# A change to a kernel

A Trainium2 kernel in raw Bass. Each change is traced through the code before it is run; then its result is given, and at the end why.

## The inputs

From the reference program:

~~~python
kernel_name = 'mk_dlrm_tower_d1_rec_r8_602d09'
~~~

The reference program's inputs, by name, type and shape:

~~~text
dense_ctx: float32 [512, 16]
ids: int32 [512, 27]
tbl_0: float32 [125000, 128]
tbl_1: float32 [1000, 128]
tbl_2: float32 [12500, 128]
tbl_3: float32 [12500, 128]
tbl_4: float32 [1250, 128]
tbl_5: float32 [12500, 128]
tbl_6: float32 [12500, 128]
tbl_7: float32 [12500, 128]
tbl_8: float32 [1250, 128]
tbl_9: float32 [12500, 128]
tbl_10: float32 [12500, 128]
tbl_11: float32 [12500, 128]
tbl_12: float32 [1000, 128]
tbl_13: float32 [1000, 128]
tbl_14: float32 [1250, 128]
tbl_15: float32 [1000, 128]
tbl_16: float32 [12500, 128]
tbl_17: float32 [1000, 128]
tbl_18: float32 [1250, 128]
tbl_19: float32 [1000, 128]
tbl_20: float32 [1000, 128]
tbl_21: float32 [1000, 128]
tbl_22: float32 [1000, 128]
tbl_23: float32 [1000, 128]
tbl_24: float32 [1000, 128]
tbl_25: float32 [1000, 128]
tbl_26: float32 [1000, 128]
W_top1: float32 [367, 512]
b_top1: float32 [512]
W_top2: float32 [512, 256]
b_top2: float32 [256]
W_top3: float32 [256, 1]
~~~

## The kernel

This version passes the check below. Lines that stand in the diff are not repeated here, as marked.

~~~python
from contextlib import ExitStack
import numpy as np
import concourse.bass as bass
from concourse import mybir
P = 128
# ... lines 6 to 82 stand in the diff
        def sem(name):
# ... lines 84 to 184 stand in the diff
            sp.wait_ge(stored, 16)
        @block.gpsimd
        def _(pool):
# ... lines 188 to 200 stand in the diff
        @block.tensor
# ... lines 202 to 319 stand in the diff
                    layer2(*x)
                else:
# ... lines 322 to 518 stand in the diff
    for name in arrays:
# ... lines 520 to 526 stand in the diff
~~~

## The check

Each version is built for the chip and then run in the instruction-level simulator with its race detector on. The run must end, and the outputs must be finite and agree with the reference within bounds. A version can fail by a data race, a semaphore race, a deadlock, NaN or inf, wrong values, a read of memory that it has not written, or a refusal by the build. The simulator fills memory that was never written with NaN and refuses most reads of bytes that still belong to an earlier tile.

## Change 1, to the kernel above

~~~diff
--- before.py
+++ after.py
@@ -6,77 +6,48 @@
 T = 4
 B = T * P
 F = 27
-PAIRED = 24
-SLOTS = 32
+RING = F - 1
+HALF = RING // 2
+COLS = HALF + 1
 DENSE = 16
 H1, H2 = 512, 256
-HOT = 9
-WHOLE = 8
-FIRST = 1
+N1, N2 = H1 // P, H2 // P
+KT = 4
+LAST_K = 96
+HOT = 11
 CH = 8
-HR = 125
-BATCH = 2
-RING = 5
+PAIR = 2
+ONEHOTS = 6
+RAWS = 3
+SPLITS = 4
+PER = 4
+GB = 16
 WARM = 4
-RAWS = 4
-SPLITS = 2 * BATCH
-PER = 4
-WG = [[8, 8, 8, 8]] * (T - 1) + [[8, 12, 12]]
-TURNS = 2
-PITCH = 128
-KT = 3
-EXTRA = 2
-N1, N2 = H1 // P, H2 // P
 V = [125000, 1000, 12500, 12500, 1250, 12500, 12500, 12500, 1250, 12500, 12500, 12500, 1000,
      1000, 1250, 1000, 12500, 1000, 1250, 1000, 1000, 1000, 1000, 1000, 1000, 1000, 1000]
-HOT_F = [f for f in range(F) if V[f] == CH * HR][:HOT]
+ROWS = 1000
+HOT_F = [f for f in range(F) if V[f] == ROWS][:HOT]
 GAT_F = [f for f in range(F) if f not in HOT_F]
-SINGLE = F - PAIRED
-ORDER = GAT_F + HOT_F[WHOLE:] + HOT_F[SINGLE:WHOLE] + HOT_F[:SINGLE]
-NG = [len(GAT_F) + (HOT - WHOLE if t < FIRST else 0) for t in range(T)]
-GG = [[list(range(a, min(a + PER, n))) for a in range(0, n, PER)] for n in NG]
-BATCHES = [(list(range(a, min(a + BATCH, WHOLE))), 0, B) for a in range(0, WHOLE, BATCH)] + [
-    ([k], FIRST * P, B) for k in range(WHOLE, HOT)]
+ORDER = GAT_F + HOT_F
+NG = len(GAT_F)
+GG = [list(range(a, min(a + PER, NG))) for a in range(0, NG, PER)]
+PAIRS = [list(range(a, min(a + PAIR, HOT))) for a in range(0, HOT, PAIR)]
 F32 = mybir.dt.float32
 F32R = mybir.dt.float32r
 I32 = mybir.dt.int32
+I16 = mybir.dt.int16
 U32 = mybir.dt.uint32
 ALU = mybir.AluOpType
 ACT = mybir.ActivationFunctionType
-def parts(k):
-    return [(0, CH // 2), (CH // 2, CH)] if k < BATCH else [(0, CH)]
-def pieces(k, c):
-    if k < BATCH:
-        return (c // (CH // 2)) * BATCH + k + 1
-    return BATCH + k + 1
-def loads(b):
-    new = [k for k in BATCHES[b][0] if all(k not in x[0] for x in BATCHES[:b])]
-    return [(k,) + parts(k)[i] for i in range(len(parts(new[0]) if new else [])) for k in new]
-def onehot_place(b, c):
-    serial, n = [], 0
-    for x in range(b + 1):
-        share = 1 if x < WHOLE // BATCH else 2
-        serial += [n + y // share for y in range(CH)]
-        n = serial[-1] + 1
-    v = serial[CH * b + c]
-    before = [i for i, w in enumerate(serial) if w == v - RING]
-    share = 1 if b < WHOLE // BATCH else 2
-    return v % RING, (c % share) * B, before[-1] + 1 if before else 0
-def outputs(t):
-    last = max(b for b, (_, s0, s1) in enumerate(BATCHES) if s0 <= t * P < s1)
-    return sum(len(x[0]) for x in BATCHES[:last + 1])
 STEPS = """
-    hot 0 0, hot 0 1, turn 0 0, hot 1 0, turn 0 1, dense, hot 1 1, turn 0 2, hot 2 0, turn 0 3,
-    hot 2 1, turn 0 4, turn 1 0, hot 3 0, turn 1 1, hot 3 1, turn 1 2, hot 4 0,
-    dots 0 0, turn 1 3, dots 0 1, hot 4 1, dots 0 2, turn 1 4, dots 0 3, turn 2 0,
-    dots 1 0, turn 2 1, dots 1 1, l1 0,
-    dots 1 2, turn 2 2, dots 1 3, turn 2 3, turn 2 4, l2 0, dots 2 0, l3 0, dots 2 1,
-    turn 3 0, l1 1, dots 2 2, dots 2 3, turn 3 1, turn 3 2, l2 1,
-    l1 2, turn 3 3, turn 3 4, l3 1, dots 3 0, dots 3 1, dots 3 2, l2 2, l1 3, l3 2, l2 3, l3 3"""
+    hot 0 0, hot 0 1, turn 0 0, hot 1 0, hot 1 1, turn 0 1, hot 2 0, turn 0 2, hot 2 1, turn 0 3,
+    hot 3 0, turn 1 0, hot 3 1, turn 1 1, hot 4 0, hot 4 1, turn 1 2, hot 5 0, hot 5 1,
+    dots 0 0, dots 0 1, turn 1 3, l1 0, dots 1 0, dots 1 1, l2 0, l3 0, turn 2 0, l1 1, turn 2 1, l2 1, l3 1,
+    turn 2 2, turn 2 3, dots 2 0, dots 2 1, turn 3 0, l1 2, turn 3 1, l2 2, l3 2, turn 3 2, turn 3 3,
+    dots 3 0, dots 3 1, l1 3, l2 3, l3 3"""
 STEPS = [(x.split()[0], *map(int, x.split()[1:])) for x in STEPS.split(",")]
-def build(nc, ids, ids_hot, dense, tables, w1, w1_dense, b1, w2, b2, w3, consts, take_c, out):
-    turns = [x[1:] for x in STEPS if x[0] == "turn"]
-    dots = [x[1:] for x in STEPS if x[0] == "dots"]
+TURNS = [x[1:] for x in STEPS if x[0] == "turn"]
+def build(nc, ids, ids_hot, hot_rows, tables, dense, w1, w2, wb, consts, take_c, out):
     with ExitStack() as ctx:
         def sb(name, shape, dt=F32):
             return ctx.enter_context(nc.sbuf_tensor(name, shape, dt))
@@ -84,101 +55,70 @@
             return ctx.enter_context(nc.semaphore(name))
         ids_sb = sb("ids_sb", [P, T * F], I32)
         csb = sb("csb", [P, P + CH])
-        mask = sb("mask", [P, KT + EXTRA], I32)
+        mask = sb("mask", [P, HALF], I32)
         warm = sb("warm", [P, 512])
-        idsb = sb("idsb", [P, 2, BATCH * B], I32)
-        raw = sb("raw", [P, RAWS, CH, P])
-        hi = sb("hi", [P, SPLITS, CH, P], F32R)
-        lo = sb("lo", [P, SPLITS, CH, P], F32R)
-        onehot = sb("onehot", [P, RING, BATCH * B], F32R)
-        E = sb("E", [P, 2, max(NG), P])
-        eT = sb("eT", [P, B, SLOTS])
-        G = sb("G", [P, T, KT, P])
+        idsb = sb("idsb", [P, HOT, B], I16)
+        raw = sb("raw", [P, RAWS, CH * P])
+        hi = sb("hi", [P, SPLITS, CH * P], F32R)
+        lo = sb("lo", [P, SPLITS, CH * P], F32R)
+        onehot = sb("onehot", [P, ONEHOTS, PAIR * B], F32R)
+        E = sb("E", [P, T, NG, P])
+        eT = sb("eT", [P, B, F])
+        G = sb("G", [P, KT, B])
         w1_sb = sb("w1_sb", [P, KT, H1])
-        w1d = sb("w1d", [P, H1])
-        w1d_parts = sb("w1d_parts", [P, H1], F32R)
-        dense_parts = sb("dense_parts", [P, T, P], F32R)
         w2_sb = sb("w2_sb", [P, N1, H2])
-        wb = sb("wb", [P, N1 + 2 * N2])
-        dn = sb("dn", [P, T, DENSE])
-        dn4 = sb("dn4", [P, T, 4, 32])
-        h1 = sb("h1", [P, 2, N1, P])
-        h2 = sb("h2", [P, 2, N2, P])
+        wb_sb = sb("wb_sb", [P, 2 * N2])
+        h1 = sb("h1", [P, 2, H1])
+        h2 = sb("h2", [P, 2, H2])
         y = sb("y", [P, T])
         ident = csb[:, 0:P]
         ps = ctx.enter_context(nc.psum_tensor("ps", [P, 8, 512], F32))
-        TURN, MLP = 4, 6
+        TURN, DOTS, L1, L2 = 2, 4, 0, 1
         ids_in, const_in, dense_in, w_in = sem("ids_in"), sem("const_in"), sem("dense_in"), sem("w_in")
-        w1d_in = sem("w1d_in")
-        idsb_in = [sem(f"idsb_in{b}") for b in range(len(BATCHES))]
-        piece_in = [sem(f"piece_in{i}") for i in range(sum(len(loads(b)) for b in range(len(BATCHES))))]
-        gathered = {(t, g): sem(f"gathered{t}_{g}") for t in range(T) for g in range(len(GG[t]))}
-        warm_set = sem("warm_set")
+        idsb_in = [sem(f"idsb_in{b}") for b in range(len(PAIRS))]
+        raw_in = [sem(f"raw_in{k}") for k in range(HOT)]
+        gathered = {(t, g): sem(f"gathered{t}_{g}") for t in range(T) for g in range(len(GG))}
+        warm_set, G_zero = sem("warm_set"), sem("G_zero")
         hi_done, lo_done = sem("hi_done"), sem("lo_done")
-        onehot_done, onehot_used, hot_out = sem("onehot_done"), sem("onehot_used"), sem("hot_out")
+        onehot_done, onehot_used = sem("onehot_done"), sem("onehot_used")
+        hot_out = sem("hot_out")
         turn_done, turn_out = sem("turn_done"), sem("turn_out")
-        last_turn_out = sem("last_turn_out")
-        dn4_zero, dense_set, dense_turned = sem("dn4_zero"), sem("dense_set"), sem("dense_turned")
-        dense_hi, dense_lo, w1d_hi, w1d_lo = sem("dense_hi"), sem("dense_lo"), sem("w1d_hi"), sem("w1d_lo")
-        dots_done, base_out = sem("dots_done"), sem("base_out")
-        over_done, dots_out = sem("over_done"), sem("dots_out")
-        l1_done, l1_out_s, l1_out_v = sem("l1_done"), sem("l1_out_s"), sem("l1_out_v")
-        l2_done, l2_out_s, l2_out_v = sem("l2_done"), sem("l2_out_s"), sem("l2_out_v")
+        dots_done, base_out, dots_out = sem("dots_done"), sem("base_out"), sem("dots_out")
+        l1_done, l1_out = sem("l1_done"), sem("l1_out")
+        l2_done, l2_out = sem("l2_done"), sem("l2_out")
         l3_done, l3_out, stored = sem("l3_done"), sem("l3_out"), sem("stored")
         block = ctx.enter_context(nc.Block())
-        def window_bank(t, w):
-            return (3 if t == T - 1 else 2) * (w % 2)
-        def own(i, s, first, k, step=4):
-            t, w = dots[i]
-            bank = window_bank(t, w)
-            ng, g0 = WG[t][w], sum(WG[t][:w])
-            src = ps[32 * s:32 * s + 32, bank:bank + ng // 4, :].rearrange("p k c -> p (k c)")
-            src = src[:, 0:ng * PITCH].rearrange("p (g c) -> p g c", c=PITCH)
-            a = s * F + first
-            src = src[:, :, a:a + step * (k - 1) + 1:step].rearrange("p g k -> p k g")
-            return src, slice(4 * g0 + s, 4 * (g0 + ng), 4), ng
         def hot_bank(b, j):
-            return MLP + 1 if b == len(BATCHES) - 1 else (BATCH * b + j) % 4
-        def l1_bank(t, n):
-            return {T - 2: 2, T - 1: 3}.get(t, MLP) + n // 2
-        def l2_bank(t, n):
-            return (0 if t == T - 1 else MLP) + n
-        def l3_bank(t):
-            return 5 if t == T - 1 else MLP
+            return 4 * (b % 2) + j
+        def dots_bank(t):
+            return DOTS + 2 * (t % 2)
+        def spread(t, s, first, n):
+            b0 = dots_bank(t)
+            src = ps[32 * s:32 * s + F, b0:b0 + 2, 0:GB * F].rearrange("p b (g j) -> p j b g", j=F)
+            return src[:, first:first + 4 * (n - 1) + 1:4, :, :]
+        def place(t, s, m, n):
+            c0 = t * P + 32 * s
+            return G[32 * m:32 * m + F, 0:n, c0:c0 + 32].rearrange("p k (b g) -> p k b g", b=2)
         @block.sync
         def _(sp):
             sp.dma_start(ids_sb[:, :], ids).then_inc(ids_in, 16)
-            i = 0
-            for b, (ks, s0, s1) in enumerate(BATCHES):
-                def ids_of_batch():
-                    if b >= 2:
-                        sp.wait_ge(onehot_done, CH * (b - 1))
-                    a0, a1 = ks[0] * B + s0, ks[-1] * B + s1
-                    sp.dma_start(idsb[0:HR, b % 2, 0:a1 - a0],
-                                 ids_hot[:, a0:a1].to_broadcast([HR, a1 - a0])).then_inc(idsb_in[b], 16)
-                if b == 1:
-                    ids_of_batch()
-                for k, c0, c1 in loads(b):
+            sp.dma_start(raw[:, 0, :], hot_rows[:, 0, :]).then_inc(raw_in[0], 16)
+            sp.dma_start(idsb[:, 0:PAIR, :], ids_hot[:, 0:PAIR, :].to_broadcast([P, PAIR, B])).then_inc(idsb_in[0], 16)
+            sp.dma_start(raw[:, 1, :], hot_rows[:, 1, :]).then_inc(raw_in[1], 16)
+            for b in range(1, len(PAIRS)):
+                k0, k1 = PAIRS[b][0], PAIRS[b][-1] + 1
+                sp.dma_start(idsb[:, k0:k1, :],
+                             ids_hot[:, k0:k1, :].to_broadcast([P, k1 - k0, B])).then_inc(idsb_in[b], 16)
+                for k in PAIRS[b]:
                     if k >= RAWS:
-                        sp.wait_ge(lo_done, pieces(k - RAWS, CH - 1))
-                    sp.dma_start(raw[0:HR, k % RAWS, c0:c1, :],
-                                 tables[HOT_F[k]].rearrange("(p c) d -> p c d", c=CH)[:, c0:c1, :]
-                                 ).then_inc(piece_in[i], 16)
-                    i += 1
-                    if i == 1:
-                        ids_of_batch()
-                        sp.dma_start(csb[:, :], consts).then_inc(const_in, 16)
-                if b == 1:
-                    sp.dma_start(dn[:, :, :], dense.rearrange("(p t) f -> p t f", t=T)).then_inc(dense_in, 16)
-                if b >= 2:
-                    ids_of_batch()
+                        sp.wait_ge(lo_done, k - RAWS + 1)
+                    sp.dma_start(raw[:, k % RAWS, :], hot_rows[:, k, :]).then_inc(raw_in[k], 16)
                 if b == 2:
+                    sp.wait_ge(G_zero, 1)
+                    sp.dma_start(G[64:64 + DENSE + 1, KT - 1, :], dense).then_inc(dense_in, 16)
                     sp.dma_start(w1_sb[:, :, :], w1).then_inc(w_in, 16)
-                    sp.dma_start(w1d[:, :], w1_dense).then_inc(w1d_in, 16)
                     sp.dma_start(w2_sb[:, :, :], w2.rearrange("(k p) n -> p k n", p=P)).then_inc(w_in, 16)
-                    sp.dma_start(wb[:, 0:N1], b1).then_inc(w_in, 16)
-                    sp.dma_start(wb[:, N1:N1 + N2], b2).then_inc(w_in, 16)
-                    sp.dma_start(wb[:, N1 + N2:], w3).then_inc(w_in, 16)
+                    sp.dma_start(wb_sb[:, :], wb).then_inc(w_in, 16)
                     sp.dma_start(mask[:, :], take_c).then_inc(w_in, 16)
             sp.wait_ge(l3_out, T)
             sp.dma_start(out.rearrange("(p t) f -> p (t f)", t=T), y[:, :]).then_inc(stored, 16)
@@ -188,13 +128,11 @@
             pool.memset(warm[:, :], 0.0).then_inc(warm_set, 1)
             pool.wait_ge(ids_in, 16)
             for t in range(T):
-                for g, slots in enumerate(GG[t]):
-                    if t >= 2:
-                        pool.wait_ge(turn_done, turns.index((t - 2, g)) + 1)
+                for g, slots in enumerate(GG):
                     for slot in slots:
                         f = ORDER[slot]
                         pool.indirect_dma_start(
-                            out=E[:, t % 2, slot, :], out_offset=None, in_=tables[f],
+                            out=E[:, t, slot, :], out_offset=None, in_=tables[f],
                             in_offset=bass.IndirectOffsetOnAxis(
                                 ap=ids_sb[:, t * F + f:t * F + f + 1].bitcast(U32), axis=0),
                         ).then_inc(gathered[t, g], 16)
@@ -202,118 +140,81 @@
         def _(pe):
             def hot(b, half):
                 if half == 0 and b >= 2:
-                    pe.wait_ge(hot_out, BATCH * (b - 1))
+                    pe.wait_ge(hot_out, PAIR * (b - 1))
                 for c in range(half * CH // 2, (half + 1) * CH // 2):
                     u = CH * b + c
                     pe.wait_ge(onehot_done, u + 1)
-                    ks, s0, s1 = BATCHES[b]
-                    buffer, col, _ = onehot_place(b, c)
-                    for j, k in enumerate(ks):
-                        if c % (CH // 2) == 0:
-                            pe.wait_ge(hi_done, pieces(k, c))
-                            pe.wait_ge(lo_done, pieces(k, c))
-                        cols = onehot[0:HR, buffer, col + j * (s1 - s0):col + (j + 1) * (s1 - s0)]
-                        acc = ps[:, hot_bank(b, j), 0:s1 - s0]
-                        pe.matmul(acc, hi[0:HR, k % SPLITS, c, :], cols,
-                                  start=(c == 0), stop=False)
-                        mm = pe.matmul(acc, lo[0:HR, k % SPLITS, c, :], cols,
-                                       start=False, stop=(c == CH - 1))
+                    for j, k in enumerate(PAIRS[b]):
+                        if c == 0:
+                            pe.wait_ge(lo_done, k + 1)
+                        rows = slice(c * P, (c + 1) * P)
+                        cols = onehot[:, u % ONEHOTS, j * B:(j + 1) * B]
+                        acc = ps[:, hot_bank(b, j), :]
+                        pe.matmul(acc, hi[:, k % SPLITS, rows], cols, start=(c == 0), stop=False)
+                        mm = pe.matmul(acc, lo[:, k % SPLITS, rows], cols, start=False, stop=(c == CH - 1))
                     mm.then_inc(onehot_used, 1)
-            def turn_dense():
-                pe.wait_ge(dense_set, 1)
-                for t in range(T):
-                    mm = pe.transpose(ps[:, MLP, t * P:(t + 1) * P],
-                                      dn4[:, t, :, :].rearrange("p q f -> p (q f)"), ident)
-                mm.then_inc(dense_turned, 1)
             def turn(t, g):
-                i = turns.index((t, g))
-                pe.wait_ge(gathered[t, g], 16 * len(GG[t][g]))
-                if i >= TURNS:
-                    pe.wait_ge(turn_out, i - TURNS + 1)
-                for q, slot in enumerate(GG[t][g]):
-                    mm = pe.transpose(ps[:, TURN + i % TURNS, q * P:(q + 1) * P],
-                                      E[:, t % 2, slot, :], ident)
+                i = TURNS.index((t, g))
+                pe.wait_ge(gathered[t, g], 16 * len(GG[g]))
+                if i >= 2:
+                    pe.wait_ge(turn_out, i - 1)
+                for q, slot in enumerate(GG[g]):
+                    mm = pe.transpose(ps[:, TURN + i % 2, q * P:(q + 1) * P], E[:, t, slot, :], ident)
                 mm.then_inc(turn_done, 1)
-            def window(t, w):
-                i = dots.index((t, w))
-                if w == 0:
-                    if t == T - 1:
-                        pe.wait_ge(turn_out, len(turns) - 1)
-                        pe.wait_ge(last_turn_out, 1)
-                    else:
-                        pe.wait_ge(turn_out, turns.index((t, len(GG[t]) - 1)) + 1)
-                    if t in (0, FIRST):
-                        pe.wait_ge(hot_out, outputs(t))
-                if i >= 2:
-                    pe.wait_ge(dots_out, i if (t, w) == (T - 1, 0) else i - 1)
-                if (t, w) == (T - 1, 1):
-                    pe.wait_ge(l1_out_s, N1 * t)
-                for g in range(WG[t][w]):
-                    c0 = t * P + 4 * (sum(WG[t][:w]) + g)
-                    at = (g % 4) * PITCH
-                    mm = pe.matmul(ps[:, window_bank(t, w) + g // 4, at:at + 4 * F],
-                                   eT[:, c0:c0 + 4, :].rearrange("p s f -> p (s f)"),
-                                   eT[:, c0:c0 + 4, 0:F], start=True, stop=True)
+            def dots(t, half):
+                if half == 0:
+                    pe.wait_ge(turn_out, TURNS.index((t, len(GG) - 1)) + 1)
+                    if t == 0:
+                        pe.wait_ge(hot_out, HOT)
+                    if t >= 2:
+                        pe.wait_ge(dots_out, 4 * (t - 1))
+                for g in range(GB):
+                    for s in range(4):
+                        c = t * P + 32 * s + GB * half + g
+                        mm = pe.matmul(ps[32 * s:32 * s + F, dots_bank(t) + half, g * F:(g + 1) * F],
+                                       eT[:, c, :], eT[:, c, :], start=True, stop=True)
                 mm.then_inc(dots_done, 1)
             def layer1(t):
                 if t == 0:
-                    pe.wait_ge(hot_out, outputs(T - 1))
-                    pe.wait_ge(w_in, 96)
-                    pe.wait_ge(w1d_lo, 2)
-                    pe.wait_ge(dense_lo, 1)
-                elif t < T - 2:
-                    pe.wait_ge(l3_out, t)
+                    pe.wait_ge(w_in, 64)
+                    pe.wait_ge(dense_in, 16)
                 else:
-                    pe.wait_ge(dots_out, dots.index((t, len(WG[t]) - 1 if t == T - 2 else 1)) + 1)
-                for n in range(N1):
-                    pe.matmul(ps[:, l1_bank(t, n), n * P:(n + 1) * P],
-                              w1d_parts[:, n * P:(n + 1) * P], dense_parts[:, t, :],
-                              start=(n % 2 == 0), stop=False, skip_group_check=True)
-                pe.wait_ge(dots_out, dots.index((t, len(WG[t]) - 1)) + 1)
+                    pe.wait_ge(l1_out, t)
+                pe.wait_ge(dots_out, 4 * (t + 1))
                 for n in range(N1):
                     for k in range(KT):
-                        mm = pe.matmul(ps[:, l1_bank(t, n), n * P:(n + 1) * P],
-                                       w1_sb[:, k, n * P:(n + 1) * P], G[:, t, k, :],
-                                       start=False, stop=(k == KT - 1), skip_group_check=True)
-                    if n % 2:
-                        mm.then_inc(l1_done, 1)
+                        rows = LAST_K if k == KT - 1 else P
+                        mm = pe.matmul(ps[:, L1, n * P:(n + 1) * P], w1_sb[0:rows, k, n * P:(n + 1) * P],
+                                       G[0:rows, k, t * P:(t + 1) * P], start=(n == 0 and k == 0),
+                                       stop=(k == KT - 1), skip_group_check=True)
+                mm.then_inc(l1_done, 1)
             def layer2(t):
-                if t == T - 2:
+                if t:
                     pe.wait_ge(l3_out, t)
-                for k in range(N1):
-                    if t < T - 1:
-                        pe.wait_ge(l1_out_s, N1 * (t + 1))
-                    elif k < 2:
-                        pe.wait_ge(l1_out_s, N1 * t + k + 1)
-                    else:
-                        pe.wait_ge(l1_out_v, 1)
-                    for n in range(N2):
-                        mm = pe.matmul(ps[:, l2_bank(t, n), n * P:(n + 1) * P],
-                                       w2_sb[:, k, n * P:(n + 1) * P], h1[:, t % 2, k, :],
-                                       start=(k == 0), stop=(k == N1 - 1),
-                                       skip_group_check=True)
+                pe.wait_ge(l1_out, t + 1)
+                for n in range(N2):
+                    for k in range(N1):
+                        mm = pe.matmul(ps[:, L2, n * P:(n + 1) * P], w2_sb[:, k, n * P:(n + 1) * P],
+                                       h1[:, t % 2, k * P:(k + 1) * P], start=(n == 0 and k == 0),
+                                       stop=(k == N1 - 1), skip_group_check=True)
                 mm.then_inc(l2_done, 1)
             def layer3(t):
-                pe.wait_ge(l2_out_s, t + 1)
-                if t == T - 1:
-                    pe.wait_ge(l2_out_v, 1)
+                pe.wait_ge(l2_out, t + 1)
                 for k in range(N2):
-                    mm = pe.matmul(ps[:, l3_bank(t), 0:1], h2[:, t % 2, k, :],
-                                   wb[:, N1 + N2 + k:N1 + N2 + k + 1], start=(k == 0), stop=(k == N2 - 1))
+                    mm = pe.matmul(ps[:, L2, H2:H2 + 1], h2[:, t % 2, k * P:(k + 1) * P],
+                                   wb_sb[:, N2 + k:N2 + k + 1], start=(k == 0), stop=(k == N2 - 1))
                 mm.then_inc(l3_done, 1)
             pe.wait_ge(warm_set, 1)
             for _ in range(WARM):
-                pe.matmul(ps[:, MLP, :], warm[:, 0:P], warm[:, :], start=True, stop=True)
+                pe.matmul(ps[:, 7, :], warm[:, 0:P], warm[:, :], start=True, stop=True)
             pe.wait_ge(const_in, 16)
             for kind, *x in STEPS:
                 if kind == "hot":
                     hot(*x)
-                elif kind == "dense":
-                    turn_dense()
                 elif kind == "turn":
                     turn(*x)
                 elif kind == "dots":
-                    window(*x)
+                    dots(*x)
                 elif kind == "l1":
                     layer1(*x)
                 elif kind == "l2":
@@ -322,197 +223,132 @@
                     layer3(*x)
         @block.vector
         def _(dve):
-            def low(k, c0, c1):
-                dve.wait_ge(hi_done, pieces(k, c0))
-                if k >= SPLITS:
-                    dve.wait_ge(onehot_used, CH * ((k - SPLITS) // BATCH + 1))
-                dve.tensor_tensor(lo[0:HR, k % SPLITS, c0:c1, :], raw[0:HR, k % RAWS, c0:c1, :],
-                                  hi[0:HR, k % SPLITS, c0:c1, :].bitcast(F32), ALU.subtract
-                                  ).then_inc(lo_done, 1)
+            def low(k):
+                dve.wait_ge(hi_done, k + 1)
+                dve.tensor_tensor(lo[:, k % SPLITS, :], raw[:, k % RAWS, :],
+                                  hi[:, k % SPLITS, :].bitcast(F32), ALU.subtract).then_inc(lo_done, 1)
             def columns(b, c):
-                ks, s0, s1 = BATCHES[b]
-                n = len(ks) * (s1 - s0)
-                buffer, col, used = onehot_place(b, c)
+                u, n = CH * b + c, len(PAIRS[b]) * B
                 if c == 0:
                     dve.wait_ge(idsb_in[b], 16)
-                if used:
-                    dve.wait_ge(onehot_used, used)
-                dve.tensor_scalar(onehot[0:HR, buffer, col:col + n], idsb[0:HR, b % 2, 0:n],
-                                  csb[0:HR, P + c:P + c + 1], None, ALU.is_equal
-                                  ).then_inc(onehot_done, 1)
-            dve.memset(dn4[:, :, :, :], 0.0).then_inc(dn4_zero, 1)
+                if u >= ONEHOTS:
+                    dve.wait_ge(onehot_used, u - ONEHOTS + 1)
+                k0 = PAIRS[b][0]
+                dve.tensor_scalar(onehot[:, u % ONEHOTS, 0:n],
+                                  idsb[:, k0:k0 + len(PAIRS[b]), :].rearrange("p k s -> p (k s)"),
+                                  csb[:, P + c:P + c + 1], None, ALU.is_equal).then_inc(onehot_done, 1)
             dve.wait_ge(const_in, 16)
-            for b in range(len(BATCHES)):
-                mine = loads(0) if b == 0 else []
-                following = loads(b + 1) if b + 1 < len(BATCHES) else []
+            for b in range(len(PAIRS)):
                 for c in range(CH):
                     columns(b, c)
-                    while mine and c in (0, 3) and len(mine) > (len(loads(0)) // 2 if c == 0 else 0):
-                        low(*mine.pop(0))
-                    if following and c in (5, 7):
-                        low(*following.pop(0))
-                    if b == 1 and c == 1:
-                        dve.wait_ge(dense_in, 16)
-                        dve.wait_ge(dn4_zero, 1)
-                        dve.tensor_copy(dn4[:, :, :, 0:DENSE],
-                                        dn[:, :, :].unsqueeze(2).to_broadcast([P, T, 4, DENSE])
-                                        ).then_inc(dense_set, 1)
-                    if b == 2 and c == 1:
-                        dve.wait_ge(dense_hi, 1)
-                        dve.tensor_tensor(dense_parts[64:P, :, :],
-                                          ps[64:P, MLP, :].rearrange("p (t b) -> p t b", t=T),
-                                          dense_parts[64:P, :, :].bitcast(F32), ALU.subtract
-                                          ).then_inc(dense_lo, 1)
-            dve.wait_ge(w1d_hi, 1)
-            for q in (1, 3):
-                rows = slice(32 * q, 32 * q + 32)
-                dve.tensor_tensor(w1d_parts[rows, :], w1d[rows, :], w1d_parts[rows, :].bitcast(F32),
-                                  ALU.subtract).then_inc(w1d_lo, 1)
-            dve.wait_ge(w_in, 96)
-            for i, (t, w) in enumerate(dots):
-                if (t, w) == (T - 1, 0):
-                    dve.wait_ge(turn_done, len(turns))
-                    s0, ns, bank = GG[t][-1][0], len(GG[t][-1]), TURN + (len(turns) - 1) % TURNS
-                    dve.tensor_copy(eT[:, t * P:(t + 1) * P, s0:s0 + ns],
-                                    ps[:, bank, 0:ns * P].rearrange("p (f b) -> p b f", f=ns)
-                                    ).then_inc(last_turn_out, 1)
+                    if b == 0 and c < len(PAIRS[0]):
+                        low(PAIRS[0][c])
+                    if b == 0 and c == 3:
+                        dve.memset(G[:, :, :], 0.0).then_inc(G_zero, 1)
+                    if b + 1 < len(PAIRS) and c in (4, 6) and (c - 4) // 2 < len(PAIRS[b + 1]):
+                        low(PAIRS[b + 1][(c - 4) // 2])
+            dve.wait_ge(w_in, 64)
+            for t in range(T):
                 for s in range(4):
-                    dve.wait_ge(base_out, 4 * i + s + 1)
+                    dve.wait_ge(base_out, 4 * t + s + 1)
                     for m in range(4):
-                        src, cols, ng = own(i, s, m, KT)
+                        n = 4 if m == 0 else 3
                         op = dve.copy_predicated(
-                            G[32 * m:32 * m + 32, t, :, cols],
-                            mask[32 * m:32 * m + 32, 0:KT].unsqueeze(2).to_broadcast([32, KT, ng]), src)
-                        if m == 0:
-                            op.then_inc(over_done, 1)
-                    src, cols, ng = own(i, s, F - EXTRA, EXTRA, step=1)
-                    dve.wait_ge(over_done, 4 * i + s + 1)
-                    op = dve.copy_predicated(G[0:32, t, 0:EXTRA, cols],
-                                             mask[0:32, KT:].unsqueeze(2).to_broadcast([32, EXTRA, ng]), src)
-                op.then_inc(dots_out, 1)
-            dve.wait_ge(l1_done, 2 * T)
-            for k in (2, 3):
-                op = dve.tensor_scalar(h1[:, (T - 1) % 2, k, :], ps[:, l1_bank(T - 1, k), k * P:(k + 1) * P],
-                                       wb[:, k:k + 1], 0.0, ALU.add, ALU.max)
-            op.then_inc(l1_out_v, 1)
-            dve.wait_ge(l2_done, T)
-            dve.tensor_scalar(h2[:, (T - 1) % 2, 1, :], ps[:, l2_bank(T - 1, 1), P:2 * P], wb[:, N1 + 1:N1 + 2], 0.0,
-                              ALU.add, ALU.max).then_inc(l2_out_v, 1)
+                            place(t, s, m, n),
+                            mask[32 * m:32 * m + F, m:m + 4 * (n - 1) + 1:4].unsqueeze(2).unsqueeze(3)
+                            .to_broadcast([F, n, 2, GB]), spread(t, s, m, n))
+                    op.then_inc(dots_out, 1)
         @block.scalar
         def _(act):
-            def high(i, k, c0, c1):
-                act.wait_ge(piece_in[i], 16)
+            act.dma_start(csb[:, :], consts).then_inc(const_in, 16)
+            def high(k):
+                act.wait_ge(raw_in[k], 16)
                 if k >= SPLITS:
-                    act.wait_ge(onehot_used, CH * ((k - SPLITS) // BATCH + 1))
-                act.copy(hi[0:HR, k % SPLITS, c0:c1, :], raw[0:HR, k % RAWS, c0:c1, :]).then_inc(hi_done, 1)
-            following = list(enumerate(x for b in range(len(BATCHES)) for x in loads(b)))
-            for _ in loads(0) + loads(1):
-                i, x = following.pop(0)
-                high(i, *x)
+                    act.wait_ge(onehot_used, CH * ((k - SPLITS) // PAIR + 1))
+                act.copy(hi[:, k % SPLITS, :], raw[:, k % RAWS, :]).then_inc(hi_done, 1)
+            for k in range(SPLITS):
+                high(k)
             for kind, a, b in ((*x, 0, 0)[:3] for x in STEPS):
-                if kind == "dense":
-                    act.wait_ge(dense_turned, 1)
-                    act.copy(dense_parts[:, :, :],
-                             ps[:, MLP, :].rearrange("p (t b) -> p t b", t=T)).then_inc(dense_hi, 1)
-                if (kind, a, b) == ("hot", len(BATCHES) - 2, 0):
-                    act.wait_ge(w1d_in, 16)
-                    act.copy(w1d_parts[:, :], w1d[:, :]).then_inc(w1d_hi, 1)
-                if kind == "hot":
-                    if b == 1:
-                        act.wait_ge(onehot_used, CH * (a + 1))
-                    if following and (b == 1 or a > 0):
-                        i, x = following.pop(0)
-                        high(i, *x)
-                    if b == 1:
-                        ks, s0, s1 = BATCHES[a]
-                        for j, k in enumerate(ks):
-                            slot = ORDER.index(HOT_F[k])
-                            places = eT[:, s0:s1, slot:slot + 1 if slot < PAIRED else SLOTS:SINGLE]
-                            act.copy(places, ps[:, hot_bank(a, j), 0:s1 - s0].unsqueeze(2)
-                                     .to_broadcast([P, s1 - s0, places.shape[2]])).then_inc(hot_out, 1)
-                elif kind == "turn" and (a, b) != turns[-1]:
-                    s0, ns = GG[a][b][0], len(GG[a][b])
-                    i = turns.index((a, b))
+                if kind == "hot" and b == 1:
+                    act.wait_ge(onehot_used, CH * (a + 1))
+                    for j, k in enumerate(PAIRS[a]):
+                        act.copy(eT[:, :, NG + k], ps[:, hot_bank(a, j), :]).then_inc(hot_out, 1)
+                    for k in range(SPLITS + PAIR * a, min(SPLITS + PAIR * (a + 1), HOT)):
+                        high(k)
+                elif kind == "turn":
+                    s0, ns = GG[b][0], len(GG[b])
+                    i = TURNS.index((a, b))
                     act.wait_ge(turn_done, i + 1)
                     act.copy(eT[:, a * P:(a + 1) * P, s0:s0 + ns],
-                             ps[:, TURN + i % TURNS, 0:ns * P].rearrange("p (f b) -> p b f", f=ns)).then_inc(turn_out, 1)
-                elif kind == "dots":
-                    i = dots.index((a, b))
-                    act.wait_ge(dots_done, i + 1)
+                             ps[:, TURN + i % 2, 0:ns * P].rearrange("p (f b) -> p b f", f=ns)).then_inc(turn_out, 1)
+                elif kind == "dots" and b == 1:
+                    act.wait_ge(dots_done, 2 * (a + 1))
                     for s in range(4):
                         for m in range(4):
-                            src, cols, _ = own(i, s, PAIRED // 2 + m, KT)
-                            op = act.copy(G[32 * m:32 * m + 32, a, :, cols], src)
+                            n = 4 if m < 2 else 3
+                            op = act.copy(place(a, s, m, n), spread(a, s, HALF + m, n))
                         op.then_inc(base_out, 1)
                 elif kind == "l1":
-                    for k in range(N1 if a < T - 1 else 2):
-                        if k % 2 == 0:
-                            act.wait_ge(l1_done, 2 * a + k // 2 + 1)
-                        act.activation(h1[:, a % 2, k, :], ps[:, l1_bank(a, k), k * P:(k + 1) * P], ACT.Relu,
-                                       bias=wb[:, k:k + 1]).then_inc(l1_out_s, 1)
+                    act.wait_ge(l1_done, a + 1)
+                    act.activation(h1[:, a % 2, :], ps[:, L1, :], ACT.Relu).then_inc(l1_out, 1)
                 elif kind == "l2":
                     act.wait_ge(l2_done, a + 1)
-                    for k in range(N2 if a < T - 1 else 1):
-                        op = act.activation(h2[:, a % 2, k, :], ps[:, l2_bank(a, k), k * P:(k + 1) * P],
-                                            ACT.Relu, bias=wb[:, N1 + k:N1 + k + 1])
-                    op.then_inc(l2_out_s, 1)
+                    for n in range(N2):
+                        op = act.activation(h2[:, a % 2, n * P:(n + 1) * P], ps[:, L2, n * P:(n + 1) * P],
+                                            ACT.Relu, bias=wb_sb[:, n:n + 1])
+                    op.then_inc(l2_out, 1)
                 elif kind == "l3":
                     act.wait_ge(l3_done, a + 1)
-                    act.copy(y[:, a:a + 1], ps[:, l3_bank(a), 0:1]).then_inc(l3_out, 1)
+                    act.copy(y[:, a:a + 1], ps[:, L2, H2:H2 + 1]).then_inc(l3_out, 1)
+def column_mask():
+    mask = np.zeros((4, 32, HALF), np.int32)
+    for k in range(HALF):
+        mask[:, k + 1:k + HALF + 1, k] = 1
+    return mask.reshape(P, HALF)
 def first_layer_rows():
-    rows = np.full((P, KT), -1)
-    def put(column, place, m, k):
-        slot = place if place < F else PAIRED + (place - PAIRED) % SINGLE
-        a, b = sorted((ORDER[column], ORDER[slot]))
-        rows[32 * m + place, k] = b * (b - 1) // 2 + a
-    half = PAIRED // 2
-    for c in range(half):
-        m, k = c % 4, c // 4
-        for d in range(1, half + 1):
-            put(c, (c + d) % PAIRED, m, k)
-        for d in range(1, half):
-            put(c + half, (c + half + d) % PAIRED, m, k)
-        for i in range(SINGLE):
-            put(c, PAIRED + i, m, k)
-            put(c + half, F + i, m, k)
-    put(25, 30, 0, 0)
-    put(26, 30, 0, 1)
-    put(26, 31, 0, 1)
+    rows = np.full((32, COLS), -1)
+    for k in range(HALF):
+        for i in range(RING):
+            if i != k:
+                j = k if k + 1 <= i <= k + HALF else k + HALF
+                a, b = sorted((ORDER[i], ORDER[j]))
+                rows[i, k] = b * (b - 1) // 2 + a
+    for i in range(RING):
+        a, b = sorted((ORDER[i], ORDER[RING]))
+        rows[i, HALF] = b * (b - 1) // 2 + a
     assert sorted(rows[rows >= 0]) == list(range(F * (F - 1) // 2))
     return rows
-def column_mask():
-    mask = np.zeros((P, KT + EXTRA), np.int32)
-    for c in range(PAIRED // 2):
-        mask[32 * (c % 4) + c + 1:32 * (c % 4) + c + PAIRED // 2 + 1, c // 4] = 1
-        mask[32 * (c % 4) + PAIRED:32 * (c % 4) + F, c // 4] = 1
-    mask[30, KT:] = 1
-    mask[31, KT + 1] = 1
-    return mask
 def kernel(**inputs):
     import concourse.bacc as bacc
     from concourse.bass_utils import run_bass_kernel_spmd
     W1 = np.asarray(inputs["W_top1"])
     rows = first_layer_rows()
-    w1 = np.zeros((P, KT, H1), W1.dtype)
-    w1[rows >= 0] = W1[rows[rows >= 0]]
-    w1_dense = np.zeros((4, 32, H1), W1.dtype)
-    w1_dense[:, 0:DENSE] = W1[F * (F - 1) // 2:]
+    w1 = np.zeros((4, 32, KT, H1), W1.dtype)
+    for k in range(COLS):
+        used = rows[:, k] >= 0
+        w1[k % 4, used.nonzero()[0], k // 4] = W1[rows[used, k]]
+    w1[2, 0:DENSE, KT - 1] = W1[F * (F - 1) // 2:]
+    w1[2, DENSE, KT - 1] = np.asarray(inputs["b_top1"])
     ids = np.asarray(inputs["ids"])
     consts = np.concatenate([np.eye(P), CH * np.arange(P)[:, None] + np.arange(CH)], 1).astype(np.float32)
+    hot_rows = np.zeros((HOT, P, CH * P), np.float32)
+    for k, f in enumerate(HOT_F):
+        hot_rows[k, 0:ROWS // CH] = np.asarray(inputs[f"tbl_{f}"]).reshape(ROWS // CH, CH * P)
+    dense = np.ones((DENSE + 1, B), np.float32)
+    dense[0:DENSE] = np.asarray(inputs["dense_ctx"]).reshape(P, T, DENSE).transpose(2, 1, 0).reshape(DENSE, B)
     arrays = {
         "ids": ids.reshape(P, T * F),
-        "ids_hot": ids.reshape(P, T, F)[:, :, HOT_F].transpose(2, 1, 0).reshape(1, HOT * B),
-        "dense": inputs["dense_ctx"],
-        "w1": w1,
-        "w1_dense": w1_dense.reshape(P, H1),
-        "b1": np.asarray(inputs["b_top1"]).reshape(N1, P).T,
+        "ids_hot": ids.reshape(P, T, F)[:, :, HOT_F].transpose(2, 1, 0).reshape(1, HOT, B).astype(np.int16),
+        "hot_rows": hot_rows.transpose(1, 0, 2),
+        "dense": dense,
+        "w1": w1.reshape(P, KT, H1),
         "w2": inputs["W_top2"],
-        "b2": np.asarray(inputs["b_top2"]).reshape(N2, P).T,
-        "w3": np.asarray(inputs["W_top3"]).reshape(N2, P).T,
+        "wb": np.concatenate([np.asarray(inputs["b_top2"]).reshape(N2, P).T,
+                              np.asarray(inputs["W_top3"]).reshape(N2, P).T], 1),
         "consts": consts,
         "mask": column_mask(),
     }
-    for f in range(F):
+    for f in GAT_F:
         arrays[f"tbl_{f}"] = inputs[f"tbl_{f}"]
     nc = bacc.Bacc("TRN2", target_bir_lowering=False, num_devices=1)
     aps = {}
@@ -520,7 +356,7 @@
         a = arrays[name] = np.ascontiguousarray(arrays[name])
         aps[name] = nc.dram_tensor(f"in_{name}", a.shape, mybir.dt.from_np(a.dtype), kind="ExternalInput").ap()
     out = nc.dram_tensor("out", (B, 1), F32, kind="ExternalOutput").ap()
-    build(nc, aps["ids"], aps["ids_hot"], aps["dense"], [aps[f"tbl_{f}"] for f in range(F)], aps["w1"],
-          aps["w1_dense"], aps["b1"], aps["w2"], aps["b2"], aps["w3"], aps["consts"], aps["mask"], out)
+    build(nc, aps["ids"], aps["ids_hot"], aps["hot_rows"], {f: aps[f"tbl_{f}"] for f in GAT_F}, aps["dense"],
+          aps["w1"], aps["w2"], aps["wb"], aps["consts"], aps["mask"], out)
     r = run_bass_kernel_spmd(nc, [{f"in_{n}": a for n, a in arrays.items()}], core_ids=[0])
     return r.results[0]["out"]
~~~

### Trace

1. The hunks, in order.
- Constants: HOT=11, NG=16, four gather groups, six PAIRS, RAWS=3, SPLITS=4, ONEHOTS=6, a new STEPS list.
- Buffers: `idsb` becomes int16 for all hot features, `E` holds all T tiles, `eT` has 27 slots, `G` is [P,4,512]; the w1d, dn4 and dense_parts buffers go.
- Semaphores: one `raw_in` per feature, `G_zero`, single `l1_out` and `l2_out`.
- Banks: hot 0,1,4,5; turn 2,3; dots 4,5 or 6,7; L1 0; L2/L3 1.
- SP: new loads, dense straight into `G`. Pool: no slot wait. PE: per-sample dots in column tiles. DVE and ACT: new piece order and new G copies. Host: new weight rows.

2. Space in bytes per partition: ids 432, csb 544, mask 52, warm 2048, idsb 11264, raw 12288, hi and lo 32768, onehot 24576, E 32768, eT 55296, G 8192, w1 8192, w2 4096, wb 16, h1 4096, h2 2048, y 16. The sum is 198692. The Trainium skill's SBUF page leaves about 208 KiB (212992). It fits by about 14 KB.

3. Feature counts. V equals 1000 at 1, 12, 13, 15, 17 and 19 to 26, thirteen in all. `[:HOT]` takes eleven, so GAT_F has 16 and GG four groups of 4. Slots 0..15 and NG+k = 16..26 fill all 27 of `eT`. `tables[f]` is a dict over GAT_F, and Pool only asks for `ORDER[slot]` with slot < 16. Build's twelve arguments match the call in order.

4. Raw ring. SP waits `lo_done, k - RAWS + 1`: k=3 needs 1, k=7 needs 5, k=10 needs 8. `low(k-3)` comes after `hi_done` k-2, so both readers of the slot are finished. DVE runs low 0,1 at b=0 c=0,1; low 2,3 at c=4,6; low 4,5 in b=1; low 10 at b=4 c=4. Each k appears once, in order, so the count names the feature.

5. Does `low` overwrite `lo[k%4]` under PE? It waits only for `hi_done, k + 1`, but `high(k)` first waits `onehot_used, CH*((k-SPLITS)//PAIR+1)`: k=4 needs 8, k=6 needs 16, k=10 needs 32. Those are exactly the ends of pairs 0, 1 and 3, and DVE inherits the order through `hi_done`. PE waits `lo_done, k+1`, which covers hi too.

6. Onehot ring: u=6 waits for 1, u=20 for 15, u=47 for 42, and slot u%6 was last read by u-6. PE waits for `onehot_done` u+1. Padding rows 125..127 compare ids below 1000 with 1000 or more, giving zero, and `hot_rows` is zero there, so using all 128 partitions adds only zeros. An int16 input is converted to fp32 exactly.

7. Can the hot phase deadlock? At b=1 c=4 DVE waits for high(4), which follows ACT's `onehot_used` ≥ 8; onehots 0..7 were issued in b=0. At b=2 c=4 it needs high(6), after count 16, and columns to u=15 are done. Its raw needs `lo_done` 4. ACT's high(7), queued after high(6), needs 5, from low(4). At the end, high(10) follows hot 3 1 and low(10) follows in b=4. PE's turns between wait on gathers and on earlier `turn_out`. No cycle.

8. Hot banks: b=2 waits for hot_out 2 (pair 0 left banks 0,1); b=5 waits for 8 (pair 3 left 4,5). dots 0 waits for HOT=11, which frees bank 4 and also banks 0,1 for L1 and L2. Turn i waits for i-1, the drain of i-2 in the same bank.

9. Dots output: `ps[32*s:32*s+F, dots_bank(t)+half, g*F:(g+1)*F]`. Columns end at 16·27=432, inside 512. Starts 0, 32, 64 and 96 are column tiles by the Trainium skill's TensorE page, M=27 fits each. Every matmul has start and stop, so clearing bits in the quadrant loses no partial sum. dots 2 waits for dots_out 4, dots 3 for 8; `base_out` comes before these on DVE, so both readers have finished.

10. Is there an ACT/DVE bank collision? DVE reads quadrant s after `base_out, 4*t+s+1`, when ACT has moved to quadrant s+1, or to the other bank pair. The Trainium skill's PSUM page lets different quadrants go together. Closed.

11. Shapes. `spread` gives [27,n,2,16] with steps 4, 512, 27. `place` gives [27,n,2,16], sample 32s+16b+g, as PE wrote it. Base copies: m=0 j=13,17,21,25; m=1 j=14..26; m=2 15,19,23; m=3 16,20,24. Predicated: m=0 k=0,4,8,12, others three each, to 11. Mask slices end at 13, 10, 11, 12, within HALF=13. The operands are three free dimensions, with one PSUM tensor input.

12. Host rows: column k takes dot(i,k) for i in k+1..k+13, else dot(i,k+13). That gives 13·13+13·12=325 ring pairs, plus 26 with slot 26, hence 351. The assertion holds. Row i=k and row 26 hold finite values against zero weights.

13. Who writes `G[0:96, 3]`? Rows 0..26 are k=12, rows 32..58 are k=13, rows 64..80 dense plus ones, and the gaps come from the memset. m=2 stops at plane 2, so the dense rows are not overwritten. `w1[2, DENSE, KT-1]` multiplies the ones row by the bias, so Relu without bias is right.

14. Memset against later G accesses: the dense DMA waits for `G_zero`. DVE's own `copy_predicated` needs more than program order. DVE waits `w_in, 64`, and SP issued those DMAs only after `G_zero`, so the chain is real. ACT's copies follow dots_done, which follows PE's waits on onehots that DVE issued and completed after the memset in its strict FIFO. DVE then waits for base_out.

15. Layers. `w_in` receives w1, w2, wb, mask: 64. l1 starts bank 0 once; columns of n=1..3 have clear bits and overwrite, then accumulate. l1(t) waits for l1_out t. l2 does the same in bank 1, after l3_out t; l3 uses column 256 after l2_out, when ACT has read the bank. h1[t%2] is rewritten after l1(t), which PE issues after l2(t-2). ACT's `wb_sb` read inherits `w_in` from PE's l1.

16. Late order: PE dots 0, turn 1 3, l1 0; ACT performs dots 0 1, turn 1 3, l1 0 alike, and DVE supplies dots_out 4. Dots 1 needs turn_out 8. dots 3 needs 8 from tile 1, already met for l1 1. No cycle to l3 3, and SP then stores at l3_out 4. Dense and hot ids use column t·P+p, matching `y[:, t]`.

17. No fault was found. The riskiest new access is the DVE and ACT rewriting of `G` after its memset, closed for DVE by `dve.wait_ge(w_in, 64)` behind `sp.wait_ge(G_zero, 1)` and for ACT by the `dots_done` chain of step 14. What remains is builder acceptance of the four-axis predicated copy and of the fp32 column tile at partition 96. The forecast is a pass.

Verdict before the run: it passes the check (chance of passing: 83 in 100).

### Result

The version passed the check. It also gave the right result on a Trainium2 chip.

## Why change 1 passed

A near version deadlocked:

~~~text
DeadlockException: Deadlock detected!
simulate(): machine quiescent with 43 timeline(s) still parked — deadlock:
  core 0 I-1302: parked on SemWait { wait: SyncWait { sync_type: semaphore, id: 139, ant_name: Some("hi_done"), wait_mode: sem_ge_imm, wait_value: Some(5), wait_reg: None }, receive_overhead_ns: 7 }
  core 0 I-1486: parked on SemWait { wait: SyncWait { sync_type: semaphore, id: 143, ant_name: Some("hot_done"), wait_mode: sem_ge_imm, wait_value: Some(1), wait_reg: None }, receive_overhead_ns: 8 }
[cut]
~~~

From that version to this one:

~~~diff
--- before.py
+++ after.py
@@ -82,5 +82,5 @@
         hi_done, lo_done = sem("hi_done"), sem("lo_done")
         onehot_done, onehot_used = sem("onehot_done"), sem("onehot_used")
-        hot_done, hot_out = sem("hot_done"), sem("hot_out")
+        hot_out = sem("hot_out")
         turn_done, turn_out = sem("turn_done"), sem("turn_out")
         dots_done, base_out, dots_out = sem("dots_done"), sem("base_out"), sem("dots_out")
@@ -265,5 +265,5 @@
                 act.wait_ge(raw_in[k], 16)
                 if k >= SPLITS:
-                    act.wait_ge(hot_done, (k - SPLITS) // PAIR + 1)
+                    act.wait_ge(onehot_used, CH * ((k - SPLITS) // PAIR + 1))
                 act.copy(hi[:, k % SPLITS, :], raw[:, k % RAWS, :]).then_inc(hi_done, 1)
             for k in range(SPLITS):
~~~

The new pair scheme reuses four `hi` and `lo` slots for eleven hot features, so `high(4)` must wait until PE has finished with slot 0. The line `act.wait_ge(onehot_used, CH * ((k - SPLITS) // PAIR + 1))` asks for 8 at k=4. PE supplies it: `mm.then_inc(onehot_used, 1)` runs once per chunk, and pair 0 has eight chunks. The same form gives 16 for k=6 and 32 for k=10, the ends of pairs 1 and 3. `low(k)` inherits the protection through `dve.wait_ge(hi_done, k + 1)`.

The near version waited there on `hot_done` instead. The two versions differ only in that declaration and that wait, and the printed code increments no `hot_done`, so nothing could raise it. Its message shows I-1486 parked on `hot_done` at 1, which is the value for k=4. I-1302, parked on `hi_done` at 5, is likely `low(4)` on DVE, starved by that missing `high(4)`. The deciding rule comes from code and message together: a wait needs a semaphore that some reachable instruction increments to the awaited value, before the waiter's own progress is needed.

The trace in hindsight. The forecast was right. Step 5 decided it by matching the waits 8, 16 and 32 to the ends of pairs 0, 1 and 3, and step 7 followed `high(4)` and DVE's wait at b=1 c=4, the very places where the near version stopped. Step 17 ranks the `G` memset as riskiest; that risk closes through `w_in` for DVE and through `dots_done` for ACT, but the near run exposes the `high` wait instead. The result settles the two doubts left open in step 17: the predicated copy with three free dimensions and the fp32 output at partition 96 are accepted, and the chip gave the right result.

To carry over. When a change reuses buffer slots behind a semaphore wait, find the instruction that increments that exact semaphore and check that its count reaches the awaited value at the last reader of the old slot, without needing the waiter first.
